# A change to a kernel

A Trainium2 kernel in raw Bass. Each change is traced through the code before it is run; then its result is given, and at the end why.

## The inputs

The reference program's inputs, by name, type and shape:

~~~text
x: float32 [8, 128, 512]
itok_B_0_7: int32 [8]
condB_scale: float32 [8]
itok_Bx4096x4096_0_255: int32 [8, 512, 512]
condB_wscale: float32 [8]
itok_Bx4096_0_255: int32 [8, 512]
condB_bscale: float32 [8]
_lenS: int32 [8]
L0_cond_W: float32 [512, 512]
L0_cond_Wr: float32 [8, 512]
L0_cond_A: float32 [8, 16, 512]
L0_cond_B: float32 [8, 512, 16]
L1_cond_weight: float32 [512, 512]
L1_cond_bias: float32 [512]
~~~

## The kernel

This version passes the check below.

~~~python
import concourse.bass as bass
from concourse import mybir
from contextlib import ExitStack
P = 128
BATCH = 8
SEQ = 128
D = 512
E = 8
R = 16
NW = 8
TOP_K = 2
LANG_BIAS = 5.0
SCALING = 2.0
KC = D // P
TOK = BATCH * SEQ
HALVES = 2
TH = TOK // HALVES
TILES = TOK // P
TPH = TILES // HALVES
ER = E * R
AG = ER + E
XW = 2 * D + AG
PAIRS = KC // 2
PD = 2 * D
QUADS = NW // 2
WQ_PIECES = PAIRS * QUADS
WQ_SLOTS = 6
SF = 3 * NW + KC
WARM = 7
XW = 2 * D + AG
def cond_resid_kernel(nc, xw_t, x1_t, be_t, w1_t, wq_t, small_t, out_t):
    fp32 = mybir.dt.float32
    f32r = mybir.dt.float32r
    bf16 = mybir.dt.bfloat16
    i32 = mybir.dt.int32
    u32 = mybir.dt.uint32
    ALU = mybir.AluOpType
    ACT = mybir.ActivationFunctionType
    AX = mybir.AxisListType
    ctx = ExitStack()
    with ctx:
        def sb(name, shape, dt=fp32):
            return ctx.enter_context(nc.sbuf_tensor(name, shape, dt))
        def sem(name):
            return ctx.enter_context(nc.semaphore(name))
        xw = sb("xw", [P, KC, XW])
        w0 = xw[:, :, 0:D]
        x0 = xw[:, :, D:2 * D]
        ag = xw[:, :, 2 * D:XW]
        x1 = sb("x1", [P, KC, TH])
        be = sb("be", [P, D])
        act_hi = sb("act_hi", [P, 3, KC, TH], f32r)
        act_lo = sb("act_lo", [P, 3, KC, TH], f32r)
        Y_SLOT = [2, 0]
        w0_hi = sb("w0_hi", [P, KC, D], f32r)
        w0_lo = sb("w0_lo", [P, KC, D], f32r)
        be_hi = sb("be_hi", [P, D], f32r)
        be_lo = sb("be_lo", [P, D], f32r)
        w1 = sb("w1", [P, PAIRS, PD])
        w1_hi = sb("w1_hi", [P, PAIRS, PD], f32r)
        w1_lo = sb("w1_lo", [P, PAIRS, PD], f32r)
        wq = sb("wq", [P, WQ_SLOTS, 2, PD], i32)
        hx = sb("hx", [P, TILES, AG])
        hg = sb("hg", [P, TILES, ER])
        hgT_hi = sb("hgT_hi", [P, HALVES, TH], f32r)
        hgT_lo = sb("hgT_lo", [P, HALVES, TH], f32r)
        small = sb("small", [P, SF + 2 * NW + KC * NW])
        sf = small[:, 0:SF]
        scale, wscale, bscale = (sf[:, i * NW:(i + 1) * NW] for i in range(3))
        bias_o = sf[:, 3 * NW:3 * NW + KC]
        si = small[:, SF:].bitcast(i32)
        expert = si[:, 0:NW]
        sif = sb("sif", [P, 2 * NW + KC * NW])
        wcoef = sb("wcoef", [P, NW])
        bcoef = sb("bcoef", [P, NW])
        slen = sb("slen", [P, NW])
        shift = slen[:, 0:1]
        bprod = sb("bprod", [P, KC, NW])
        bsum = sb("bsum", [P, KC])
        b1 = sb("b1", [P, KC])
        lane = sb("lane", [P, TOP_K, E])
        lbias = sb("lbias", [P, TILES, E])
        lg = sb("lg", [P, TILES, E])
        top = sb("top", [P, TILES, 8])
        topi = sb("topi", [P, TILES, 8], u32)
        gap = sb("gap", [P, TILES])
        wts = sb("wts", [P, TILES, TOP_K])
        hot = sb("hot", [P, TILES, TOP_K, E])
        gates = sb("gates", [P, TILES, E])
        ident = sb("ident", [P, P])
        zeros = sb("zeros", [P, TH], bf16)
        tab = sb("tab", [P, 1])
        bank = [ctx.enter_context(nc.psum_tensor(f"bank{i}", [P, TH], fp32)) for i in range(8)]
        L0_BANK = [[0, 1, 2, 3], [4, 5, 6, 0]]
        H_BANK = [4 + n % 4 for n in range(TILES)]
        T_BANK = 7
        L1_BANK = [[1, 2, 3, 7], [4, 5, 6]]
        LAST_BANK = [0, 1]
        LAST_PIECE = HALVES * KC - 1
        OUT_PIECES = [(n // KC, n % KC, slice(0, TH)) for n in range(LAST_PIECE)]
        OUT_PIECES += [(HALVES - 1, KC - 1, slice(c, c + TH // 2)) for c in (0, TH // 2)]
        w0k0_in = sem("w0k0_in")
        x0k0_in = sem("x0k0_in")
        xw_in = [sem(f"xw_in{k}") for k in range(KC)]
        be_in = sem("be_in")
        x1_in = [sem(f"x1_in{j}") for j in range(2)]
        w1_in = [sem(f"w1_in{q}") for q in range(PAIRS)]
        wq_in = [sem(f"wq_in{j}") for j in range(WQ_PIECES)]
        small_in = sem("small_in")
        out_stored = sem("out_stored")
        x_hi = sem("x_hi")
        sif_s = sem("sif_s")
        w0_hi_s = sem("w0_hi_s")
        be_hi_s = sem("be_hi_s")
        w1_shifted = sem("w1_shifted")
        w1_hi_s = sem("w1_hi_s")
        hx_out = sem("hx_out")
        wts_s = sem("wts_s")
        hgT_hi_s = sem("hgT_hi_s")
        y_hi = sem("y_hi")
        out_s = sem("out_s")
        zeros_s = sem("zeros_s")
        w0_first_hi = sem("w0_first_hi")
        w0_lo_s = sem("w0_lo_s")
        x_lo = sem("x_lo")
        be_lo_s = sem("be_lo_s")
        gap_s = sem("gap_s")
        hg_s = sem("hg_s")
        hgT_lo_s = sem("hgT_lo_s")
        y_lo = sem("y_lo")
        dw = [sem(f"dw{k}") for k in range(KC)]
        w1_lo1_s = sem("w1_lo1_s")
        dve_step = sem("dve_step")
        lane_s = sem("lane_s")
        ident0 = sem("ident0")
        ident_s = sem("ident_s")
        w0_diag = sem("w0_diag")
        wcoef_s = sem("wcoef_s")
        shift_s = sem("shift_s")
        b1_s = sem("b1_s")
        ident1_s = sem("ident1_s")
        pool_step = sem("pool_step")
        w1_lo0_s = sem("w1_lo0_s")
        tile_mm = sem("tile_mm")
        l0_mm = sem("l0_mm")
        hgT_mm = sem("hgT_mm")
        l1_mm = sem("l1_mm")
        def x_of(h, k):
            return x0[:, k, :] if h == 0 else x1[:, k, :]
        block = ctx.enter_context(nc.Block())
        @block.sync
        def _(sp):
            def load_wq(j):
                if j >= WQ_SLOTS:
                    for k in range(2):
                        sp.wait_ge(dw[k], 2 * (j - WQ_SLOTS + 1))
                q, d = j // QUADS, 2 * (j % QUADS)
                sp.dma_start(wq[:, j % WQ_SLOTS, :, :], wq_t[:, q, d:d + 2, :]).then_inc(wq_in[j], 16)
            sp.dma_start(xw[:, 0, D:XW], xw_t[:, 0, D:XW]).then_inc(x0k0_in, 16)
            sp.dma_start(xw[:, 0, 0:D], xw_t[:, 0, 0:D]).then_inc(w0k0_in, 16)
            for k in range(1, KC):
                sp.dma_start(xw[:, k, :], xw_t[:, k, :]).then_inc(xw_in[k], 16)
            sp.dma_start(small[:, :], small_t).then_inc(small_in, 16)
            for j in range(2):
                sp.dma_start(x1[:, 2 * j:2 * j + 2, :], x1_t[:, 2 * j:2 * j + 2, :]).then_inc(x1_in[j], 16)
            for q in range(PAIRS):
                sp.dma_start(w1[:, q, :], w1_t[:, q, :]).then_inc(w1_in[q], 16)
                for j in range(q * QUADS, (q + 1) * QUADS):
                    load_wq(j)
                    if j == 1:
                        sp.dma_start(be[:, :], be_t).then_inc(be_in, 16)
            for n, (h, o, c) in enumerate(OUT_PIECES):
                sp.wait_ge(out_s, n + 1)
                sp.dma_start(out_t[:, h, o, c], xw[:, o, h * D + c.start:h * D + c.stop]).then_inc(out_stored, 16)
            sp.wait_ge(out_stored, 16 * len(OUT_PIECES))
        @block.gpsimd
        def _(pool):
            steps = [0]
            def link(ins):
                steps[0] += 1
                ins.then_inc(pool_step, 1)
                pool.wait_ge(pool_step, steps[0])
            def constants():
                pool.wait_ge(small_in, 16)
                nc.gpsimd.tensor_tensor(wcoef[:, :], scale, wscale, ALU.mult).then_inc(wcoef_s, 1)
                nc.gpsimd.tensor_tensor(bcoef[:, :], scale, bscale, ALU.mult)
                pool.wait_ge(sif_s, 1)
                link(nc.gpsimd.tensor_tensor(slen[:, :], scale, sif[:, NW:2 * NW], ALU.mult))
                n = NW // 2
                while n:
                    ins = nc.gpsimd.tensor_tensor(slen[:, 0:n], slen[:, 0:n], slen[:, n:2 * n], ALU.add)
                    link(ins) if n > 1 else ins.then_inc(shift_s, 1)
                    n //= 2
                link(nc.gpsimd.tensor_tensor(bprod[:, :, :], bcoef[:, :].unsqueeze(1).to_broadcast([P, KC, NW]),
                                             sif[:, 2 * NW:].rearrange("p (k i) -> p k i", k=KC), ALU.mult))
                n = NW // 2
                while n:
                    link(nc.gpsimd.tensor_tensor(bprod[:, :, 0:n], bprod[:, :, 0:n], bprod[:, :, n:2 * n], ALU.add))
                    n //= 2
                link(nc.gpsimd.tensor_tensor(bsum[:, :], bprod[:, :, 0:1].rearrange("p k i -> p (k i)"), bias_o, ALU.add))
                nc.gpsimd.tensor_tensor(b1[:, :], bsum[:, :], shift.to_broadcast([P, KC]), ALU.add).then_inc(b1_s, 1)
            nc.gpsimd.memset(ident[:, :], 0.0).then_inc(ident0, 1)
            nc.gpsimd.iota(lane[:, :, :], pattern=[[0, TOP_K], [1, E]], base=0, channel_multiplier=0,
                           allow_small_or_imprecise_dtypes=True).then_inc(lane_s, 1)
            pool.wait_ge(ident0, 1)
            nc.gpsimd.affine_select(out=ident[:, :], in_=ident[:, :], compare_op=ALU.not_equal, fill=1.0,
                                    base=0, pattern=[[-1, P]], channel_multiplier=1).then_inc(ident_s, 1)
            pool.wait_ge(ident_s, 1)
            for k in range(1, KC):
                pool.wait_ge(xw_in[k], 16)
                dg = w0[:, k, k * P:(k + 1) * P]
                nc.gpsimd.tensor_tensor(dg, dg, ident[:, :], ALU.add).then_inc(w0_diag, 1)
            pool.wait_ge(lane_s, 1)
            constants()
            for k in range(2):
                c = slice(k * D, (k + 1) * D)
                pool.wait_ge(w1_hi_s, k + 1)
                nc.gpsimd.tensor_tensor(w1_lo[:, 0, c], w1[:, 0, c], w1_hi[:, 0, c].bitcast(fp32),
                                        ALU.subtract).then_inc(w1_lo0_s, 1)
            pool.wait_ge(dw[2], 3)
            pool.wait_ge(dw[3], 1)
            for k in range(2, KC):
                c = (k % 2) * D + k * P
                nc.gpsimd.tensor_tensor(w1[:, 1, c:c + P], w1[:, 1, c:c + P], ident[:, :],
                                        ALU.add).then_inc(ident1_s, 1)
        @block.scalar
        def _(act):
            act.wait_ge(zeros_s, 1)
            nc.scalar.activation(tab[:, :], zeros[:, 0:1], ACT.Sigmoid)
            def split_x(h, k):
                nc.scalar.copy(act_hi[:, h, k, :], x_of(h, k)).then_inc(x_hi, 1)
            def add_shift(q):
                act.wait_ge(w1_in[q], 16)
                nc.scalar.activation(w1[:, q, :], w1[:, q, :], ACT.Identity,
                                     bias=shift).then_inc(w1_shifted, 1)
            def evacuate(n):
                act.wait_ge(tile_mm, n + 1)
                nc.scalar.copy(hx[:, n, :], bank[H_BANK[n]][:, 0:AG]).then_inc(hx_out, 1)
            def split_hgT(h):
                act.wait_ge(hgT_mm, h + 1)
                nc.scalar.copy(hgT_hi[:, h, :], bank[T_BANK][:, :]).then_inc(hgT_hi_s, 1)
            def split_y(n):
                h, m = n // KC, n % KC
                act.wait_ge(l0_mm, n + 1)
                nc.scalar.copy(act_hi[:, Y_SLOT[h], m, :], bank[L0_BANK[h][m]][:, :]).then_inc(y_hi, 1)
            def split_w1(k):
                act.wait_ge(dw[k], NW)
                nc.scalar.copy(w1_hi[:, k // 2, (k % 2) * D:(k % 2 + 1) * D],
                               w1[:, k // 2, (k % 2) * D:(k % 2 + 1) * D]).then_inc(w1_hi_s, 1)
            act.wait_ge(x0k0_in, 16)
            split_x(0, 0)
            for k in range(1, KC):
                act.wait_ge(xw_in[k], 16)
                split_x(0, k)
                act.wait_ge(w0_diag, k)
                nc.scalar.copy(w0_hi[:, k, :], w0[:, k, :]).then_inc(w0_hi_s, 1)
            act.wait_ge(small_in, 16)
            nc.scalar.copy(sif[:, :], si[:, :]).then_inc(sif_s, 1)
            for k in range(KC):
                act.wait_ge(x1_in[k // 2], 16)
                split_x(1, k)
            act.wait_ge(shift_s, 1)
            add_shift(0)
            for n in range(TILES):
                evacuate(n)
            act.wait_ge(gap_s, 1)
            for j, sign in ((0, -1.0), (1, 1.0)):
                nc.scalar.activation(wts[:, :, j], gap[:, :], ACT.Sigmoid, scale=sign).then_inc(wts_s, 1)
            act.wait_ge(be_in, 16)
            nc.scalar.copy(be_hi[:, :], be[:, :]).then_inc(be_hi_s, 1)
            add_shift(1)
            split_hgT(0)
            split_y(0)
            split_w1(0)
            split_y(1)
            split_w1(1)
            split_y(2)
            split_y(3)
            split_hgT(1)
            for n in range(KC, 2 * KC):
                split_y(n)
            split_w1(2)
            split_w1(3)
            act.wait_ge(b1_s, 1)
            for n, (h, o, c) in enumerate(OUT_PIECES):
                act.wait_ge(l1_mm, n + 1)
                b = L1_BANK[h][o] if n < LAST_PIECE else LAST_BANK[n - LAST_PIECE]
                nc.scalar.activation(xw[:, o, h * D + c.start:h * D + c.stop], bank[b][:, 0:c.stop - c.start], ACT.Identity,
                                     bias=b1[:, o:o + 1]).then_inc(out_s, 1)
        @block.vector
        def _(dve):
            steps = [0]
            def link(ins):
                steps[0] += 1
                ins.then_inc(dve_step, 1)
                dve.wait_ge(dve_step, steps[0])
            def x_low(h, k):
                dve.wait_ge(x_hi, KC * h + k + 1)
                nc.vector.tensor_tensor(act_lo[:, h, k, :], x_of(h, k), act_hi[:, h, k, :].bitcast(fp32),
                                        ALU.subtract).then_inc(x_lo, 1)
            def w0_low(k):
                nc.vector.tensor_tensor(w0_lo[:, k, :], w0[:, k, :], w0_hi[:, k, :].bitcast(fp32),
                                        ALU.subtract).then_inc(w0_lo_s, 1)
            def w0_rows(k):
                x_low(0, k)
                dve.wait_ge(w0_hi_s, k)
                w0_low(k)
            def language_bias():
                dve.wait_ge(small_in, 16)
                dve.wait_ge(lane_s, 1)
                link(nc.vector.tensor_tensor(lbias[:, :, :], lane[:, 0, :].unsqueeze(1).to_broadcast([P, TILES, E]),
                                             expert.unsqueeze(2).to_broadcast([P, TILES, E]), ALU.is_equal))
                link(nc.vector.tensor_scalar(lbias[:, :, :], lbias[:, :, :], LANG_BIAS, None, ALU.mult))
            def add_identity0():
                dve.wait_ge(w1_shifted, 1)
                for j in range(2):
                    c = j * D + j * P
                    last = nc.vector.tensor_tensor(w1[:, 0, c:c + P], w1[:, 0, c:c + P], ident[:, :], ALU.add)
                link(last)
            def add_delta(k, i):
                q, j = k // 2, (k // 2) * QUADS + i // 2
                c = slice((k % 2) * D, (k % 2 + 1) * D)
                dve.wait_ge(wq_in[j], 16)
                if i:
                    dve.wait_ge(dw[k], i)
                nc.vector.scalar_tensor_tensor(w1[:, q, c], wq[:, j % WQ_SLOTS, i % 2, c], wcoef[:, i:i + 1],
                                               w1[:, q, c], ALU.mult, ALU.add).then_inc(dw[k], 1)
            def add_pair(q, i):
                add_delta(2 * q, i)
                add_delta(2 * q + 1, i)
            def route():
                dve.wait_ge(hx_out, TILES)
                link(nc.vector.tensor_tensor(lg[:, :, :], hx[:, :, ER:AG], lbias[:, :, :], ALU.add))
                for n in range(TILES):
                    last = nc.vector.max(top[:, n, :], lg[:, n, :])
                link(last)
                nc.vector.tensor_tensor(gap[:, :], top[:, :, 1], top[:, :, 0], ALU.subtract).then_inc(gap_s, 1)
                for n in range(TILES):
                    last = nc.vector.max_index(topi[:, n, :], top[:, n, :], lg[:, n, :])
                link(last)
                link(nc.vector.tensor_tensor(
                    hot[:, :, :, :], lane[:, :, :].unsqueeze(1).to_broadcast([P, TILES, TOP_K, E]),
                    topi[:, :, 0:TOP_K].unsqueeze(3).to_broadcast([P, TILES, TOP_K, E]), ALU.is_equal))
                dve.wait_ge(wts_s, TOP_K)
                link(nc.vector.scalar_tensor_tensor(
                    hot[:, :, :, :].rearrange("p t j e -> p (t j) e"),
                    hot[:, :, :, :].rearrange("p t j e -> p (t j) e"), SCALING,
                    wts[:, :, :].rearrange("p t j -> p (t j)").unsqueeze(2).to_broadcast([P, TILES * TOP_K, E]),
                    ALU.mult, ALU.mult))
                link(nc.vector.tensor_tensor(gates[:, :, :], hot[:, :, 0, :], hot[:, :, 1, :], ALU.add))
                for h in range(HALVES):
                    gate(h)
            def gate(h):
                ts = slice(h * TPH, (h + 1) * TPH)
                h4 = hg[:, ts, :].rearrange("p t (e r) -> p t e r", e=E)
                hx4 = hx[:, ts, 0:ER].rearrange("p t (e r) -> p t e r", e=E)
                nc.vector.tensor_tensor(h4, hx4, gates[:, ts, :].unsqueeze(3).to_broadcast([P, TPH, E, R]),
                                        ALU.mult).then_inc(hg_s, 1)
            def hgT_low(h):
                dve.wait_ge(hgT_hi_s, h + 1)
                nc.vector.tensor_tensor(hgT_lo[:, h, :], bank[T_BANK][:, :], hgT_hi[:, h, :].bitcast(fp32),
                                        ALU.subtract).then_inc(hgT_lo_s, 1)
            def y_low(n):
                h, m = n // KC, n % KC
                dve.wait_ge(y_hi, n + 1)
                nc.vector.tensor_tensor(act_lo[:, Y_SLOT[h], m, :], bank[L0_BANK[h][m]][:, :],
                                        act_hi[:, Y_SLOT[h], m, :].bitcast(fp32), ALU.subtract).then_inc(y_lo, 1)
            def w1_low(k):
                q, c = k // 2, slice((k % 2) * D, (k % 2 + 1) * D)
                dve.wait_ge(w1_hi_s, k + 1)
                nc.vector.tensor_tensor(w1_lo[:, q, c], w1[:, q, c], w1_hi[:, q, c].bitcast(fp32),
                                        ALU.subtract).then_inc(w1_lo1_s, 1)
            nc.vector.memset(zeros[:, :], 0.0).then_inc(zeros_s, 1)
            x_low(0, 0)
            dve.wait_ge(w0k0_in, 16)
            nc.vector.tensor_copy(w0_hi[:, 0, P:D], w0[:, 0, P:D]).then_inc(w0_first_hi, 1)
            dve.wait_ge(ident_s, 1)
            link(nc.vector.tensor_tensor(w0[:, 0, 0:P], w0[:, 0, 0:P], ident[:, :], ALU.add))
            nc.vector.tensor_copy(w0_hi[:, 0, 0:P], w0[:, 0, 0:P]).then_inc(w0_first_hi, 1)
            dve.wait_ge(w0_first_hi, 2)
            w0_low(0)
            w0_rows(1)
            w0_rows(2)
            w0_rows(3)
            language_bias()
            for k in range(KC):
                x_low(1, k)
            add_identity0()
            dve.wait_ge(wcoef_s, 1)
            for i in range(3):
                add_pair(0, i)
            route()
            for i in range(3, 5):
                add_pair(0, i)
            dve.wait_ge(be_hi_s, 1)
            nc.vector.tensor_tensor(be_lo[:, :], be[:, :], be_hi[:, :].bitcast(fp32), ALU.subtract).then_inc(be_lo_s, 1)
            hgT_low(0)
            for i in range(5, NW):
                add_pair(0, i)
            for n in range(KC):
                y_low(n)
            hgT_low(1)
            dve.wait_ge(w1_shifted, PAIRS)
            add_delta(2, 0)
            add_delta(2, 1)
            add_delta(3, 0)
            add_delta(2, 2)
            for n in range(KC, 2 * KC):
                y_low(n)
            dve.wait_ge(ident1_s, 2)
            for i in range(1, NW - 2):
                add_delta(3, i)
                add_delta(2, i + 2)
            add_delta(3, NW - 2)
            w1_low(2)
            add_delta(3, NW - 1)
            w1_low(3)
        @block.tensor
        def _(pe):
            def mm3(dst, w_hi, w_lo, a_hi, a_lo, first, last):
                nc.tensor.matmul(dst, w_hi, a_hi, start=first, stop=False)
                nc.tensor.matmul(dst, w_hi, a_lo, start=False, stop=False)
                return nc.tensor.matmul(dst, w_lo, a_hi, start=False, stop=last)
            def l0_step(h, m, k):
                mm3(bank[L0_BANK[h][m]][:, :], w0_hi[:, k, m * P:(m + 1) * P], w0_lo[:, k, m * P:(m + 1) * P],
                    act_hi[:, h, k, :], act_lo[:, h, k, :], k == 0, False)
            def l0_rows(k):
                pe.wait_ge(x_hi, k + 1)
                if k:
                    pe.wait_ge(w0_hi_s, k)
                for m in range(1, KC + 1):
                    if k == 0:
                        pe.wait_ge(w0_first_hi, 1 + m // KC)
                    l0_product(w0_hi, act_hi, m % KC, k)
                pe.wait_ge(x_lo, k + 1)
                for m in range(KC):
                    l0_product(w0_hi, act_lo, m, k)
                pe.wait_ge(w0_lo_s, k + 1)
                for m in range(KC):
                    l0_product(w0_lo, act_hi, m, k)
            def l0_product(w, a, m, k):
                nc.tensor.matmul(bank[L0_BANK[0][m]][:, :], w[:, k, m * P:(m + 1) * P], a[:, 0, k, :],
                                 start=k == 0 and w is w0_hi and a is act_hi, stop=False)
            def lora_step(h, m):
                mm3(bank[L0_BANK[h][m]][:, :], be_hi[:, m * P:(m + 1) * P], be_lo[:, m * P:(m + 1) * P],
                    hgT_hi[:, h, :], hgT_lo[:, h, :], False, True).then_inc(l0_mm, 1)
            def expert(n, k):
                h, c = n // TPH, (n % TPH) * P
                return nc.tensor.matmul(bank[H_BANK[n]][:, 0:AG], x_of(h, k)[:, c:c + P], ag[:, k, :],
                                        start=k == 0, stop=k == KC - 1)
            def expert_rows(k):
                pe.wait_ge(xw_in[k] if k else x0k0_in, 16)
                for n in range(TPH):
                    last = expert(n, k)
                    if k == KC - 1:
                        last.then_inc(tile_mm, 1)
            def experts(n):
                pe.wait_ge(hx_out, n - 3)
                for k in range(KC):
                    last = expert(n, k)
                last.then_inc(tile_mm, 1)
            def transpose_hg(h):
                pe.wait_ge(hg_s, h + 1)
                for j in range(TPH):
                    last = nc.tensor.transpose(bank[T_BANK][:, j * P:(j + 1) * P], hg[:, h * TPH + j, :], ident[:, :])
                last.then_inc(hgT_mm, 1)
            def l1_step(b, h, o, k, c=slice(0, TH)):
                s, w = Y_SLOT[h], (k % 2) * D + o * P
                return mm3(bank[b][:, 0:c.stop - c.start], w1_hi[:, k // 2, w:w + P], w1_lo[:, k // 2, w:w + P],
                           act_hi[:, s, k, c], act_lo[:, s, k, c], k == 0, k == KC - 1)
            pe.wait_ge(zeros_s, 1)
            for _ in range(WARM):
                nc.tensor.matmul(bank[T_BANK][:, :], zeros[:, 0:P], zeros[:, :], start=True, stop=True)
            for k in range(KC - 1):
                expert_rows(k)
                l0_rows(k)
            expert_rows(KC - 1)
            for j in range(2):
                pe.wait_ge(x1_in[j], 16)
            for n in range(TPH, TILES):
                experts(n)
            l0_rows(KC - 1)
            pe.wait_ge(hx_out, 5)
            pe.wait_ge(x_lo, 2 * KC)
            for k in range(KC):
                l0_step(1, 0, k)
            pe.wait_ge(hx_out, 6)
            for k in range(KC):
                l0_step(1, 1, k)
            pe.wait_ge(hx_out, TILES)
            pe.wait_ge(ident_s, 1)
            transpose_hg(0)
            for k in range(KC):
                l0_step(1, 2, k)
            pe.wait_ge(be_lo_s, 1)
            pe.wait_ge(hgT_lo_s, 1)
            for m in range(KC):
                lora_step(0, m)
            transpose_hg(1)
            pe.wait_ge(y_lo, 1)
            for k in range(KC):
                l0_step(1, KC - 1, k)
            pe.wait_ge(hgT_lo_s, 2)
            for m in range(KC):
                lora_step(1, m)
            pe.wait_ge(y_lo, KC)
            for k in range(2):
                pe.wait_ge(w1_lo0_s, k + 1)
                for o in range(KC):
                    l1_step(L1_BANK[0][o], 0, o, k)
            for o in range(KC - 1):
                pe.wait_ge(y_lo, KC + max(o + 1, 2))
                for k in range(2):
                    l1_step(L1_BANK[1][o], 1, o, k)
            pe.wait_ge(y_lo, 2 * KC)
            for k in range(2):
                l1_step(LAST_BANK[0], 1, KC - 1, k, OUT_PIECES[LAST_PIECE][2])
            pe.wait_ge(w1_lo1_s, 1)
            for o in range(KC):
                l1_step(L1_BANK[0][o], 0, o, 2)
            pe.wait_ge(w1_lo1_s, 2)
            for o in range(KC):
                l1_step(L1_BANK[0][o], 0, o, 3).then_inc(l1_mm, 1)
            for o in range(KC - 1):
                l1_step(L1_BANK[1][o], 1, o, 2)
                l1_step(L1_BANK[1][o], 1, o, 3).then_inc(l1_mm, 1)
            pe.wait_ge(out_s, 1)
            for n in range(2):
                for k in range(2 if n == 0 else 0, KC):
                    last = l1_step(LAST_BANK[n], 1, KC - 1, k, OUT_PIECES[LAST_PIECE + n][2])
                last.then_inc(l1_mm, 1)
def kernel(x, itok_B_0_7, condB_scale, itok_Bx4096x4096_0_255, condB_wscale, itok_Bx4096_0_255, condB_bscale,
           _lenS, L0_cond_W, L0_cond_Wr, L0_cond_A, L0_cond_B, L1_cond_weight, L1_cond_bias):
    import numpy as np
    import concourse.bacc as bacc
    from concourse import mybir as mb
    from concourse.bass_utils import run_bass_kernel_spmd
    def rows_on_partitions(m):
        return np.asarray(m).reshape(KC, P, -1).transpose(1, 0, 2)
    def every_partition(v):
        return np.ascontiguousarray(np.broadcast_to(np.asarray(v), (P, NW)))
    x = np.asarray(x).reshape(HALVES, TH, KC, P).transpose(3, 0, 2, 1)
    ag = np.concatenate([np.asarray(L0_cond_A).reshape(ER, D), np.asarray(L0_cond_Wr)], axis=0)
    be = np.asarray(L0_cond_B).transpose(0, 2, 1).reshape(ER, D)
    wq = np.asarray(itok_Bx4096x4096_0_255)
    arrays = {
        "xw_t": np.concatenate([rows_on_partitions(np.asarray(L0_cond_W).T), x[:, 0], rows_on_partitions(ag.T)], axis=2),
        "x1_t": x[:, 1],
        "be_t": be,
        "w1_t": rows_on_partitions(np.asarray(L1_cond_weight).T).reshape(P, PAIRS, PD),
        "wq_t": wq.transpose(2, 0, 1).reshape(PAIRS, 2, P, NW, D).transpose(2, 0, 3, 1, 4).reshape(P, PAIRS, NW, PD),
        "small_t": np.concatenate([
            every_partition(condB_scale), every_partition(condB_wscale), every_partition(condB_bscale),
            np.asarray(L1_cond_bias).reshape(KC, P).T, every_partition(itok_B_0_7).view(np.float32),
            every_partition(_lenS).view(np.float32),
            np.ascontiguousarray(np.asarray(itok_Bx4096_0_255).reshape(NW, KC, P).transpose(2, 1, 0).reshape(P, -1)
                                 ).view(np.float32)], axis=1),
    }
    nc = bacc.Bacc("TRN2", target_bir_lowering=False, num_devices=1)
    args = []
    for name in arrays:
        arrays[name] = np.ascontiguousarray(arrays[name])
        a = arrays[name]
        args.append(nc.dram_tensor(name, a.shape, mb.dt.from_np(a.dtype), kind="ExternalInput").ap())
    out = nc.dram_tensor("out_t", (P, HALVES, KC, TH), mb.dt.float32, kind="ExternalOutput").ap()
    cond_resid_kernel(nc, *args, out)
    r = run_bass_kernel_spmd(nc, [arrays], core_ids=[0])
    out_t = r.results[0]["out_t"]
    return out_t.transpose(1, 3, 2, 0).reshape(BATCH, SEQ, D)
~~~

## The check

Each version is built for the chip and then run in the instruction-level simulator with its race detector on. The run must end, and the outputs must be finite and agree with the reference within bounds. A version can fail by a data race, a semaphore race, a deadlock, NaN or inf, wrong values, a read of memory that it has not written, or a refusal by the build. The simulator fills memory that was never written with NaN and refuses most reads of bytes that still belong to an earlier tile.

## Change 1, to the kernel above

~~~diff
--- before.py
+++ after.py
@@ -28,7 +28,7 @@
 SF = 3 * NW + KC
 WARM = 7
 XW = 2 * D + AG
-def cond_resid_kernel(nc, xw_t, x1_t, be_t, w1_t, wq_t, small_t, out_t):
+def cond_resid_kernel(nc, x0k0_t, w0k0_t, xw_t, x1_t, be_t, w1_t, wq_t, small_t, out_t):
     fp32 = mybir.dt.float32
     f32r = mybir.dt.float32r
     bf16 = mybir.dt.bfloat16
@@ -88,7 +88,7 @@
         hot = sb("hot", [P, TILES, TOP_K, E])
         gates = sb("gates", [P, TILES, E])
         ident = sb("ident", [P, P])
-        zeros = sb("zeros", [P, TH], bf16)
+        ones = nc.const_aps.tensor(1.0, [P, TH], bf16)
         tab = sb("tab", [P, 1])
         bank = [ctx.enter_context(nc.psum_tensor(f"bank{i}", [P, TH], fp32)) for i in range(8)]
         L0_BANK = [[0, 1, 2, 3], [4, 5, 6, 0]]
@@ -105,6 +105,7 @@
         be_in = sem("be_in")
         x1_in = [sem(f"x1_in{j}") for j in range(2)]
         w1_in = [sem(f"w1_in{q}") for q in range(PAIRS)]
+        wq_first_in = [sem(f"wq_first_in{i}") for i in range(2)]
         wq_in = [sem(f"wq_in{j}") for j in range(WQ_PIECES)]
         small_in = sem("small_in")
         out_stored = sem("out_stored")
@@ -119,7 +120,6 @@
         hgT_hi_s = sem("hgT_hi_s")
         y_hi = sem("y_hi")
         out_s = sem("out_s")
-        zeros_s = sem("zeros_s")
         w0_first_hi = sem("w0_first_hi")
         w0_lo_s = sem("w0_lo_s")
         x_lo = sem("x_lo")
@@ -130,6 +130,7 @@
         y_lo = sem("y_lo")
         dw = [sem(f"dw{k}") for k in range(KC)]
         w1_lo1_s = sem("w1_lo1_s")
+        last_out_s = sem("last_out_s")
         dve_step = sem("dve_step")
         lane_s = sem("lane_s")
         ident0 = sem("ident0")
@@ -154,24 +155,30 @@
                 if j >= WQ_SLOTS:
                     for k in range(2):
                         sp.wait_ge(dw[k], 2 * (j - WQ_SLOTS + 1))
-                q, d = j // QUADS, 2 * (j % QUADS)
-                sp.dma_start(wq[:, j % WQ_SLOTS, :, :], wq_t[:, q, d:d + 2, :]).then_inc(wq_in[j], 16)
-            sp.dma_start(xw[:, 0, D:XW], xw_t[:, 0, D:XW]).then_inc(x0k0_in, 16)
-            sp.dma_start(xw[:, 0, 0:D], xw_t[:, 0, 0:D]).then_inc(w0k0_in, 16)
+                if j == 0:
+                    for i in range(2):
+                        sp.dma_start(wq[:, 0, i, :], wq_t[0, :, i, :]).then_inc(wq_first_in[i], 16)
+                    return
+                sp.dma_start(wq[:, j % WQ_SLOTS, :, :], wq_t[j]).then_inc(wq_in[j], 16)
+            sp.dma_start(xw[:, 0, D:XW], x0k0_t).then_inc(x0k0_in, 16)
+            sp.dma_start(xw[:, 0, 0:D], w0k0_t).then_inc(w0k0_in, 16)
             for k in range(1, KC):
-                sp.dma_start(xw[:, k, :], xw_t[:, k, :]).then_inc(xw_in[k], 16)
+                sp.dma_start(xw[:, k, :], xw_t[k - 1]).then_inc(xw_in[k], 16)
             sp.dma_start(small[:, :], small_t).then_inc(small_in, 16)
             for j in range(2):
-                sp.dma_start(x1[:, 2 * j:2 * j + 2, :], x1_t[:, 2 * j:2 * j + 2, :]).then_inc(x1_in[j], 16)
+                sp.dma_start(x1[:, 2 * j:2 * j + 2, :], x1_t[j]).then_inc(x1_in[j], 16)
             for q in range(PAIRS):
-                sp.dma_start(w1[:, q, :], w1_t[:, q, :]).then_inc(w1_in[q], 16)
+                sp.dma_start(w1[:, q, :], w1_t[q]).then_inc(w1_in[q], 16)
                 for j in range(q * QUADS, (q + 1) * QUADS):
                     load_wq(j)
                     if j == 1:
                         sp.dma_start(be[:, :], be_t).then_inc(be_in, 16)
             for n, (h, o, c) in enumerate(OUT_PIECES):
-                sp.wait_ge(out_s, n + 1)
-                sp.dma_start(out_t[:, h, o, c], xw[:, o, h * D + c.start:h * D + c.stop]).then_inc(out_stored, 16)
+                if n < len(OUT_PIECES) - 1:
+                    sp.wait_ge(out_s, n + 1)
+                else:
+                    sp.wait_ge(last_out_s, 1)
+                sp.dma_start(out_t[h, o, :, c], xw[:, o, h * D + c.start:h * D + c.stop]).then_inc(out_stored, 16)
             sp.wait_ge(out_stored, 16 * len(OUT_PIECES))
         @block.gpsimd
         def _(pool):
@@ -225,8 +232,7 @@
                                         ALU.add).then_inc(ident1_s, 1)
         @block.scalar
         def _(act):
-            act.wait_ge(zeros_s, 1)
-            nc.scalar.activation(tab[:, :], zeros[:, 0:1], ACT.Sigmoid)
+            nc.scalar.activation(tab[:, :], ones[:, 0:1], ACT.Sigmoid)
             def split_x(h, k):
                 nc.scalar.copy(act_hi[:, h, k, :], x_of(h, k)).then_inc(x_hi, 1)
             def add_shift(q):
@@ -282,7 +288,7 @@
             split_w1(2)
             split_w1(3)
             act.wait_ge(b1_s, 1)
-            for n, (h, o, c) in enumerate(OUT_PIECES):
+            for n, (h, o, c) in enumerate(OUT_PIECES[:-1]):
                 act.wait_ge(l1_mm, n + 1)
                 b = L1_BANK[h][o] if n < LAST_PIECE else LAST_BANK[n - LAST_PIECE]
                 nc.scalar.activation(xw[:, o, h * D + c.start:h * D + c.stop], bank[b][:, 0:c.stop - c.start], ACT.Identity,
@@ -320,7 +326,7 @@
             def add_delta(k, i):
                 q, j = k // 2, (k // 2) * QUADS + i // 2
                 c = slice((k % 2) * D, (k % 2 + 1) * D)
-                dve.wait_ge(wq_in[j], 16)
+                dve.wait_ge(wq_in[j] if j else wq_first_in[i], 16)
                 if i:
                     dve.wait_ge(dw[k], i)
                 nc.vector.scalar_tensor_tensor(w1[:, q, c], wq[:, j % WQ_SLOTS, i % 2, c], wcoef[:, i:i + 1],
@@ -370,10 +376,9 @@
                 dve.wait_ge(w1_hi_s, k + 1)
                 nc.vector.tensor_tensor(w1_lo[:, q, c], w1[:, q, c], w1_hi[:, q, c].bitcast(fp32),
                                         ALU.subtract).then_inc(w1_lo1_s, 1)
-            nc.vector.memset(zeros[:, :], 0.0).then_inc(zeros_s, 1)
-            x_low(0, 0)
             dve.wait_ge(w0k0_in, 16)
             nc.vector.tensor_copy(w0_hi[:, 0, P:D], w0[:, 0, P:D]).then_inc(w0_first_hi, 1)
+            x_low(0, 0)
             dve.wait_ge(ident_s, 1)
             link(nc.vector.tensor_tensor(w0[:, 0, 0:P], w0[:, 0, 0:P], ident[:, :], ALU.add))
             nc.vector.tensor_copy(w0_hi[:, 0, 0:P], w0[:, 0, 0:P]).then_inc(w0_first_hi, 1)
@@ -415,6 +420,11 @@
             w1_low(2)
             add_delta(3, NW - 1)
             w1_low(3)
+            h, o, c = OUT_PIECES[-1]
+            dve.wait_ge(b1_s, 1)
+            dve.wait_ge(l1_mm, len(OUT_PIECES))
+            nc.vector.tensor_scalar(xw[:, o, h * D + c.start:h * D + c.stop], bank[LAST_BANK[1]][:, 0:TH // 2],
+                                    b1[:, o:o + 1], None, ALU.add).then_inc(last_out_s, 1)
         @block.tensor
         def _(pe):
             def mm3(dst, w_hi, w_lo, a_hi, a_lo, first, last):
@@ -468,9 +478,8 @@
                 s, w = Y_SLOT[h], (k % 2) * D + o * P
                 return mm3(bank[b][:, 0:c.stop - c.start], w1_hi[:, k // 2, w:w + P], w1_lo[:, k // 2, w:w + P],
                            act_hi[:, s, k, c], act_lo[:, s, k, c], k == 0, k == KC - 1)
-            pe.wait_ge(zeros_s, 1)
             for _ in range(WARM):
-                nc.tensor.matmul(bank[T_BANK][:, :], zeros[:, 0:P], zeros[:, :], start=True, stop=True)
+                nc.tensor.matmul(bank[T_BANK][:, :], ones[:, 0:P], ones, start=True, stop=True)
             for k in range(KC - 1):
                 expert_rows(k)
                 l0_rows(k)
@@ -543,12 +552,16 @@
     ag = np.concatenate([np.asarray(L0_cond_A).reshape(ER, D), np.asarray(L0_cond_Wr)], axis=0)
     be = np.asarray(L0_cond_B).transpose(0, 2, 1).reshape(ER, D)
     wq = np.asarray(itok_Bx4096x4096_0_255)
+    xw = np.concatenate([rows_on_partitions(np.asarray(L0_cond_W).T), x[:, 0], rows_on_partitions(ag.T)], axis=2)
     arrays = {
-        "xw_t": np.concatenate([rows_on_partitions(np.asarray(L0_cond_W).T), x[:, 0], rows_on_partitions(ag.T)], axis=2),
-        "x1_t": x[:, 1],
+        "x0k0_t": xw[:, 0, D:],
+        "w0k0_t": xw[:, 0, 0:D],
+        "xw_t": xw[:, 1:].transpose(1, 0, 2),
+        "x1_t": x[:, 1].reshape(P, 2, 2, TH).transpose(1, 0, 2, 3),
         "be_t": be,
-        "w1_t": rows_on_partitions(np.asarray(L1_cond_weight).T).reshape(P, PAIRS, PD),
-        "wq_t": wq.transpose(2, 0, 1).reshape(PAIRS, 2, P, NW, D).transpose(2, 0, 3, 1, 4).reshape(P, PAIRS, NW, PD),
+        "w1_t": rows_on_partitions(np.asarray(L1_cond_weight).T).reshape(P, PAIRS, PD).transpose(1, 0, 2),
+        "wq_t": wq.transpose(2, 0, 1).reshape(PAIRS, 2, P, NW, D).transpose(0, 3, 2, 1, 4).reshape(
+            PAIRS, QUADS, 2, P, PD).transpose(0, 1, 3, 2, 4).reshape(WQ_PIECES, P, 2, PD),
         "small_t": np.concatenate([
             every_partition(condB_scale), every_partition(condB_wscale), every_partition(condB_bscale),
             np.asarray(L1_cond_bias).reshape(KC, P).T, every_partition(itok_B_0_7).view(np.float32),
@@ -562,8 +575,8 @@
         arrays[name] = np.ascontiguousarray(arrays[name])
         a = arrays[name]
         args.append(nc.dram_tensor(name, a.shape, mb.dt.from_np(a.dtype), kind="ExternalInput").ap())
-    out = nc.dram_tensor("out_t", (P, HALVES, KC, TH), mb.dt.float32, kind="ExternalOutput").ap()
+    out = nc.dram_tensor("out_t", (HALVES, KC, P, TH), mb.dt.float32, kind="ExternalOutput").ap()
     cond_resid_kernel(nc, *args, out)
     r = run_bass_kernel_spmd(nc, [arrays], core_ids=[0])
     out_t = r.results[0]["out_t"]
-    return out_t.transpose(1, 3, 2, 0).reshape(BATCH, SEQ, D)
+    return out_t.transpose(0, 3, 1, 2).reshape(BATCH, SEQ, D)
~~~

### Trace

1. Hunks in order.
- Signature: `x0k0_t, w0k0_t` are added before `xw_t`.
- `zeros` (SBUF, bf16) becomes `ones = nc.const_aps.tensor(1.0, [P, TH], bf16)`.
- Semaphores: two `wq_first_in` and `last_out_s` are added, `zeros_s` is removed.
- SP: piece 0 of `wq` is two DMAs. The xw, x1, w1 and wq sources are indexed by leading blocks. The last output DMA waits on `last_out_s`, and the destination is `out_t[h, o, :, c]`.
- ACT: the table warm-up reads `ones` with no wait, and the output loop runs over `OUT_PIECES[:-1]`.
- DVE: `add_delta` waits on `wq_first_in[i]` when j is 0. The memset is gone and `x_low(0, 0)` moves after the first `w0_hi` copy. A final `tensor_scalar` reads bank 1 and writes `xw`.
- PE: the warm-up reads `ones` with no wait.
- Host: arrays are relaid out, and so is the output.

2. Argument order. The dict gives x0k0_t, w0k0_t, xw_t, x1_t, be_t, w1_t, wq_t, small_t, and `*args` passes them in that order. The signature lists the same eight, then `out_t`. Nothing is shifted.

3. Do the host layouts hold the old values?
- Host `xw` is [128, 4, 1024+AG] with AG = 136. `xw[:, 0, D:]` is [128, 648] and the destination `xw[:, 0, D:XW]` is 648 wide. `xw[:, 0, 0:D]` is [128, 512].
- `xw[:, 1:].transpose(1, 0, 2)` is [3, 128, 1160]. k=1 reads block 0 and k=3 reads block 2, which is old row k each time.
- x1: [128, 4, 512] becomes [128, 2, 2, 512] and then [2, 128, 2, 512]. Block j holds k = 2j and 2j+1.
- w1 is [2, 128, 1024], block q.
- wq: (in, NW, out) is reshaped to (2, 2, 128, 8, 512). `transpose(0, 3, 2, 1, 4)` gives (pair, i, p, half, out), the reshape gives (2, 4, 2, 128, 1024), and the next transpose gives (pair, quad, p, 2, 1024), flattened to [8, 128, 2, 1024]. Block 5 is pair 1, quad 1, samples 2 and 3. The old form had q = 1 and d = 2. These agree.

4. Output: `out_t` is [2, 4, 128, 512]. Piece 0 writes [0, 0, :, 0:512], piece 4 writes [1, 0, :, 0:512], piece 7 writes [1, 3, :, 0:256] and piece 8 writes [1, 3, :, 256:512]. All 8 blocks are covered. `transpose(0, 3, 1, 2)` gives (half, token, KC, P), so feature = o*128 + p, as before.

5. Is every `wq` read still covered? For q=0, i=0 or 1, j = 0, and the wait is `wq_first_in[0]` or `wq_first_in[1]` at 16, each fed by one DMA that fills `wq[:, 0, i, :]`. The read is `wq[:, 0, i, c]`, inside that part. At i=2, j = 1 and `wq_in[1]` applies. For q=1, i=0, j = 4, which is non-zero. `wq_in[0]` has neither increment nor wait. One semaphore per transfer fits the Trainium skill's DMA page: only the full 16 says that all of a transfer's bytes landed.

6. Slot 0 reuse: `load_wq(6)` still waits for dw[0] and dw[1] at 2, so both samples of slot 0 have been read by both halves. It also follows the waits of DVE on both first DMAs, so the DMA writes are ordered. `return` leaves only the helper; at j = 1 the `be` DMA is still issued. j = 7 waits for 4, as before.

7. `ones`: who writes it? The builder's constant store does. The printed lines do not show its initialisation or which (value, dtype) pairs it offers. The `[P, TH]` request is a broadcast view of a constant. bf16 is a legal dtype for both matmul operands and for an ACT input. `ones[:, 0:P]` is [128, 128] stationary and `ones` is 512 moving, which fills one bank of fp32. A repeated source element breaks no read rule. Activations already have an implicit zero bias taken without a semaphore, but that alone proves nothing about a bf16 one. This stays a small risk.

8. Does the warm-up leave harm? Each product is 128.0 in bank 7 with start=True. The first real use of bank 7 is `expert(3, 0)`, start at k == 0, on the same PE queue, where the skill's matmuls complete in program order. The bits are cleared and the data in the columns used is overwritten. Columns 136 to 511 keep 128.0 until `transpose_hg(0)`, whose four transposes fill all 512 before ACT reads the bank. The values are finite and never read. `tab` is never read either.

9. Removed waits: `zeros_s` was held by ACT and PE only, and both waits are gone. PE next waits `x0k0_in`, and ACT next waits `x0k0_in`. Neither relied on DVE's memset for anything else.

10. DVE reorder. The first op waits `w0k0_in` and copies `w0[:, 0, 128:512]`. Then x_low(0, 0) waits x_hi at 1, from ACT after `x0k0_in`. PE row 0 waits x_hi 1, w0_first_hi 1 and 2, then x_lo 1. DVE's second copy needs only `ident_s` from Pool, which needs only `ident0`. There is no cycle. `x_lo` reaches 1 before 2, and `w0_first_hi` is raised 1 then 2 on the FIFO DVE. `w0_low(0)` still waits for 2.

11. Final piece. OUT_PIECES has 7 + 2 = 9 entries. `l1_mm` increments are 4 + 3 + 2 = 9, and DVE waits for 9. ACT handles n = 0 to 7; n = 7 waits 8 and reads `LAST_BANK[0]` = 0. SP waits out_s 1 to 8, then `last_out_s` 1. out_s totals 8, so no wait for 9 remains.

12. Can banks collide? DVE reads bank 1 after the ninth increment, when PE has finished its last matmul. ACT's read of bank 1 was piece 0, and PE waited `out_s` at 1 before writing bank 1 again. At the same time ACT may read bank 0 (piece 7) or banks 4, 5 and 6, but never bank 1. There is no pair on one bank.

13. Does the DVE write to `xw[:, 3, 768:1024]` race? Those bytes were x0 row 3. Readers: ACT split_x(0, 3) is followed by x_hi 4, which DVE awaited. DVE x_low(0, 3) signals x_lo, which PE awaited within the l0 row, so `l1_mm` covers it. PE's `expert` reads precede `l1_mm` in completion order. The DMA `xw_in[3]` landed before split_x. ACT's piece 7 writes 512 to 767, and SP's reads of other pieces use other columns or rows. All are disjoint.

14. Operands of the new op: fp32 PSUM [128, 256] as the single tensor input, `b1[:, 3:4]` as an fp32 [P, 1] scalar, fp32 SBUF output. All are legal for VectorE. `b1` is written by Pool with `b1_s`, and DVE waits `b1_s`. Pool's last work waits dw[2] 3 and dw[3] 1, reached before DVE gets here, so no loop forms. The arithmetic equals Identity plus bias.

15. Weighing: layouts, counts and orders all close. The riskiest new access is DVE's bank 1 read with its `xw` write, closed by `dve.wait_ge(l1_mm, len(OUT_PIECES))`. The residue is whether the builder holds a bf16 1.0 constant. The forecast is a pass.

Verdict before the run: it passes the check (chance of passing: 92 in 100).

### Result

The version passed the check. It also gave the right result on a Trainium2 chip.

## Why change 1 passed

A near version failed with a data race:

~~~text
PsumBankConflict: PSUM bank conflict (core 0): Activation READ(bank1) and the earlier DVE READ(bank1) both use PSUM bank 1, partitions 0-31, and nothing orders them: the earlier instruction is DVE instruction #88 and engine Activation is only synchronized with DVE instructions through #87.
[cut]
~~~

From that version to this one:

~~~diff
--- before.py
+++ after.py
@@ -131,5 +131,5 @@
         dw = [sem(f"dw{k}") for k in range(KC)]
         w1_lo1_s = sem("w1_lo1_s")
-        out_half_s = sem("out_half_s")
+        last_out_s = sem("last_out_s")
         dve_step = sem("dve_step")
         lane_s = sem("lane_s")
@@ -175,7 +175,8 @@
                         sp.dma_start(be[:, :], be_t).then_inc(be_in, 16)
             for n, (h, o, c) in enumerate(OUT_PIECES):
-                sp.wait_ge(out_s, n + 1)
-                if n > LAST_PIECE:
-                    sp.wait_ge(out_half_s, 1)
+                if n < len(OUT_PIECES) - 1:
+                    sp.wait_ge(out_s, n + 1)
+                else:
+                    sp.wait_ge(last_out_s, 1)
                 sp.dma_start(out_t[h, o, :, c], xw[:, o, h * D + c.start:h * D + c.stop]).then_inc(out_stored, 16)
             sp.wait_ge(out_stored, 16 * len(OUT_PIECES))
@@ -288,8 +289,7 @@
             split_w1(3)
             act.wait_ge(b1_s, 1)
-            for n, (h, o, c) in enumerate(OUT_PIECES):
+            for n, (h, o, c) in enumerate(OUT_PIECES[:-1]):
                 act.wait_ge(l1_mm, n + 1)
                 b = L1_BANK[h][o] if n < LAST_PIECE else LAST_BANK[n - LAST_PIECE]
-                c = slice(c.start, c.stop - P) if n > LAST_PIECE else c
                 nc.scalar.activation(xw[:, o, h * D + c.start:h * D + c.stop], bank[b][:, 0:c.stop - c.start], ACT.Identity,
                                      bias=b1[:, o:o + 1]).then_inc(out_s, 1)
@@ -424,6 +424,6 @@
             dve.wait_ge(b1_s, 1)
             dve.wait_ge(l1_mm, len(OUT_PIECES))
-            nc.vector.tensor_scalar(xw[:, o, h * D + c.stop - P:h * D + c.stop], bank[LAST_BANK[1]][:, P:2 * P],
-                                    b1[:, o:o + 1], None, ALU.add).then_inc(out_half_s, 1)
+            nc.vector.tensor_scalar(xw[:, o, h * D + c.start:h * D + c.stop], bank[LAST_BANK[1]][:, 0:TH // 2],
+                                    b1[:, o:o + 1], None, ALU.add).then_inc(last_out_s, 1)
         @block.tensor
         def _(pe):
~~~

The easiest place to break is PSUM bank 1, which holds the last output piece. ACT's loop now runs over `OUT_PIECES[:-1]`, so its only bank 1 read is piece 0. PE passes `pe.wait_ge(out_s, 1)` before it writes the piece 8 matmuls there, and DVE passes `dve.wait_ge(l1_mm, len(OUT_PIECES))`, a wait for 9, before its `tensor_scalar`. ACT's read, PE's writes and DVE's read of bank 1 are therefore in one chain.

The near version shared piece 8. ACT ran all nine pieces, cutting the last with `c.stop - P` and so reading columns 0 to 127, while DVE read `bank[LAST_BANK[1]][:, P:2 * P]`. Both waited only for `l1_mm` to reach 9, and nothing ordered them against each other. The message gives Activation READ(bank1) against DVE READ(bank1), with Activation synchronized only through DVE #87. It prints no source line, but ACT's earlier bank 1 reads all precede PE's piece 8 matmuls, so only its piece 8 read is unordered with DVE's final read.

The deciding rule, that two unordered engines may not use one bank and partition group even for reads, comes from the message; that the columns were disjoint comes from the diff. The Trainium skill's PSUM page agrees: it counts reads against reads and disjoint columns. SP's `sp.wait_ge(last_out_s, 1)` then orders the last store. The near version on a chip: not run.

The trace in hindsight. The forecast was right. Step 12 decided it, with step 11's count of 4 + 3 + 2 = 9 increments and eight ACT pieces. Step 12 has one short list: "ACT may read bank 0 (piece 7) or banks 4, 5 and 6". PE waited only for `out_s` at 1, so ACT may still be reading banks 2, 3 and 7 for pieces 1 to 3 as well. Bank 1 is still excluded, so the conclusion stands.

Step 8 is also wrong that the transposes fill bank 7 before ACT reads it. `evacuate(3)` and `evacuate(7)` read bank 7 earlier, but only columns 0 to 135, which the `expert` matmuls have overwritten, so no 128.0 is read.

Step 7 rested on a guess about the builder's constants and on an implicit activation bias that the code does not print. The result settles that doubt: the bf16 1.0 view is available, and reading it without a wait passed the simulator. The chip's right result does not test the values of `ones`, since neither the warm-up products nor `tab` reaches the output.

To carry over. When PSUM evacuation is shared between ACT and VectorE, check that no bank and partition quadrant is read by both without an order between them, even in disjoint columns. A common wait on the matmul's semaphore orders each reader after PE, not the readers against each other.
